# A change to a kernel

A Trainium2 kernel in raw Bass. Each change is traced through the code before it is run; then its result is given, and at the end why.

## The inputs

From the reference program:

~~~python
kernel_name = 'mk_xattn_seq_d2_seqx_r8_e5b3ff'
~~~

The reference program's inputs, by name, type and shape:

~~~text
x: float32 [8, 56, 256]
ctx_2048: float32 [8, 1500, 256]
mask_BxS2_bf1: bool [8, 1500]
L0_xattn_ln1_scale: float32 [256]
L0_xattn_ln1_offset: float32 [256]
L0_xattn_wq1: float32 [256, 2048]
L0_xattn_bq1: float32 [2048]
L0_xattn_wk1: float32 [256, 2048]
L0_xattn_bk1: float32 [2048]
L0_xattn_wv1: float32 [256, 2048]
L0_xattn_bv1: float32 [2048]
L0_xattn_wo1: float32 [2048, 256]
L0_xattn_bo1: float32 [256]
L0_xattn_bias_k1: float32 [1, 1, 16, 128]
L0_xattn_bias_v1: float32 [1, 1, 16, 128]
L0_xattn_ln2_scale: float32 [256]
L0_xattn_ln2_offset: float32 [256]
L0_xattn_wq2: float32 [256, 2048]
L0_xattn_bq2: float32 [2048]
L0_xattn_wk2: float32 [256, 2048]
L0_xattn_bk2: float32 [2048]
L0_xattn_wv2: float32 [256, 2048]
L0_xattn_bv2: float32 [2048]
L0_xattn_wo2: float32 [2048, 256]
L0_xattn_bo2: float32 [256]
L0_xattn_bias_k2: float32 [1, 1, 16, 128]
L0_xattn_bias_v2: float32 [1, 1, 16, 128]
L0_xattn_ln_mlp_scale: float32 [256]
L0_xattn_ln_mlp_offset: float32 [256]
L0_xattn_w_fc1: float32 [256, 1024]
L0_xattn_b_fc1: float32 [1024]
L0_xattn_w_fc2: float32 [1024, 256]
L0_xattn_b_fc2: float32 [256]
L1_xattn_Wq: float32 [256, 256]
L1_xattn_Wk: float32 [256, 256]
L1_xattn_Wv: float32 [256, 256]
L1_xattn_Wo: float32 [256, 256]
L1_xattn_ln_gamma: float32 [256]
L1_xattn_ln_beta: float32 [256]
L1_xattn_gate: float32 [1]
~~~

## The kernel

This version passes the check below. Parts that the changes do not touch are left out, as marked.

~~~python
from contextlib import ExitStack
import concourse.bass as bass
from concourse import mybir
ALU = mybir.AluOpType
ACT = mybir.ActivationFunctionType
F32 = mybir.dt.float32
F16 = mybir.dt.float16
BF16 = mybir.dt.bfloat16
U8 = mybir.dt.uint8
AX_X = mybir.AxisListType.X
B, Q, D, T, H, F = 8, 56, 256, 1500, 16, 1024
P = 128
DC = D // P
NQ = B * Q
R = H * Q
RT = R // P
NT = -(-T // P)
TC = NT * P
# ... lines 19 to 21 left out
NB = 3
# ... lines 23 to 28 left out
KA = D // H
HW = 4
NW = H // HW
WR = HW * Q
WC = HW * KA
# ... lines 34 to 39 left out
JP = NT // PIECES
# ... lines 41 to 43 left out
UNIT = 2 * D
EPS = 1e-5
QK_SCALE = KD ** -0.5 / W_SCALE ** 2
PROB_SCALE = 4096.0
UP = 2.0 ** 14
LAG = 2
# ... lines 50 to 55 stand in the diff
OFF = [sum(SPAN[:w]) for w in range(NW + 1)]
FIRST_TILE = [(w + 1) * WR // P - (1 if (w + 1) * WR % P == 0 else 0) for w in range(NW)]
LAST_WINDOW = [ws[-1] for ws in WINDOWS]
STEP = OFF[1] + WR - BASE[1]
assert all(OFF[w] + w * WR - BASE[w] == w * STEP for w in range(NW))
# ... lines 61 to 71 left out
def build(nc, x_t, ctx_nat, ctx_t, ctx_p, mask, pack, vrows, gate, wq, wk, wv, wo, wkv2, wq2, wo2, w1, w2, scratch, out):
    es = ExitStack()
    with es:
        def sb(name, shape, dt=F32):
            return es.enter_context(nc.sbuf_tensor(name, shape, dt))
        def sem(name):
            return es.enter_context(nc.semaphore(name))
# ... lines 79 to 89 left out
        at = 2 * NT * UNIT // 2
# ... lines 91 to 115 left out
        probT = arena.bitcast(F16).rearrange("p (x r) -> p x r", x=2 * NT)
        prob = sb("prob", [P, 2, T + 4])
        WSL = DC * HPC * P
        at = 4 * WSL
# ... lines 120 to 122 left out
        at = 4 * WSL
# ... lines 124 to 135 left out
        xT = sb("xT", [P, DC, NQ])
# ... lines 137 to 153 left out
        rsc = sb("rsc", [P, 4, 2])
# ... lines 155 to 160 left out
        at = 2 * NW * STEP
        qhl = flat[:, at:at + NW * NQ].bitcast(F16).rearrange("p (w s n) -> p w s n", w=NW, s=2)
# ... lines 163 to 165 left out
        aph = flat[:, at:at + 2 * TC].bitcast(F16).rearrange("p (i n) -> p i n", i=2)
# ... lines 167 to 169 left out
        wqa = spare[:, 2 * DC * UNIT:4 * DC * UNIT].bitcast(F32).rearrange("p (c w e) -> p c w e", c=DC, w=NW)
# ... lines 171 to 176 left out
        SC = es.enter_context(nc.psum_tensor("SC", [P, 6 * 512], F32))
        S = [SC[:, i * 512:(i + 1) * 512] for i in range(NB)]
        TB = [SC[:, i * 512:(i + 1) * 512] for i in (3, 4)]
        M = SC[:, 5 * 512:6 * 512]
        PV = [es.enter_context(nc.psum_tensor(f"PV{i}", [P, 512], F32)) for i in range(2)]
# ... lines 182 to 201 left out
        as_max = sem("as_max")
        as_exp = sem("as_exp")
        as_inv = sem("as_inv")
        as_scale = sem("as_scale")
        aph_hi = sem("aph_hi")
        aph_lo = sem("aph_lo")
        apth_full = [sem(f"apth_full{k}") for k in range(2)]
        aptl_full = [sem(f"aptl_full{k}") for k in range(2)]
        apv_done = sem("apv_done")
# ... lines 211 to 214 left out
        ew_mm = sem("ew_mm")
        y_ready = sem("y_ready")
        in_pack = sem("in_pack")
        w_full = [sem(f"w_full{k}") for k in range(4)]
# ... lines 219 to 224 stand in the diff
        bvd_ready = sem("bvd_ready")
        bvm_ready = sem("bvm_ready")
        mean_ready = sem("mean_ready")
        xc_ready = sem("xc_ready")
# ... lines 229 to 245 left out
        m_lo = sem("m_lo")
# ... lines 247 to 249 left out
        aq_mm = sem("aq_mm")
        aq_hi = sem("aq_hi")
        aq_lo = sem("aq_lo")
# ... lines 253 to 326 left out
        FIRST_MLP_UNIT = 8
        MLP_UNITS = [9, 10, 11, 12, 13, 14, 15]
        PRE_UNITS = NT + 4
        SLOT_UNITS = [(4, 5), (6,), (7, 8), (9, 10), (11,), (NT, NT + 1), (NT + 2, NT + 3)]
# ... lines 331 to 333 left out
        def slot_units(y):
            b, s = divmod(y, RT)
            return [NT * (b + 1) + j for j in SLOT_UNITS[s] if 0 <= y and NT * (b + 1) + j < NT * B]
        def at_slot(table, y):
            b, s = divmod(y, RT)
            if s not in table:
                return None
# ... lines 341 to 346 stand in the diff
        def unit_out(n, half):
            v, k = n % VSLOTS * UNIT, (VSLOTS + n % KSLOTS) * UNIT
            both = core16[:, v:v + 2 * (k - v)].rearrange("p (i n) -> p i n", i=2)[:, :, 0:UNIT]
            return both.rearrange("p i (h s d) -> p i h s d", h=H, s=2)[:, :, :, half, :]
        def unit_in(bank):
            return bank.rearrange("p (i h d) -> p i h d", i=2, h=H)
# ... lines 353 to 370 stand in the diff
        @block.sync
        def _(sp):
            def weights(lo, hi):
                for n in range(lo, hi):
# ... lines 375 to 400 left out
            def token_row(l, b):
                g = B * l + b
                if g > 1:
                    sp.wait_ge(score_ready, 3 * RT * (g - 1))
                sp.wait_ge(tok_ready, l + 1)
                for n in range(4):
                    part, i = divmod(n, 2)
                    sp.dma_start(tokrow[n:n + 1, b % 2, :].rearrange("p (h q) -> p h q", h=H),
                                 tok_hl[part * H:(part + 1) * H, i, b * Q:(b + 1) * Q]).then_inc(tokrow_full[b % 2], 16)
            def mask_load(b):
                if b > 0:
                    sp.wait_ge(mask_ready, b)
                sp.dma_start(mask8[:, :], mask[b:b + 1, :].broadcast_to([P, T])).then_inc(mask_full, 16)
            def turn_probs(t):
# ... lines 415 to 418 left out
                sp.dma_start_transpose(pT[:, i, 0:NT, :], ph[:, i, 0:TC]).then_inc(pth_full[i], 16)
                sp.wait_ge(ph_lo, t + 1)
                sp.dma_start_transpose(pT[:, i, NT:2 * NT, :], ph[:, i, TC:2 * TC]).then_inc(ptl_full[i], 16)
# ... lines 422 to 427 left out
            def loads(g, s):
# ... lines 429 to 435 left out
                if g == 2 * B - 1 and s == 3:
                    sp.wait_ge(pv_done, RT * g)
                    sp.dma_start(kvraw, wkv2.rearrange("p (c e) -> p c e", c=DC)).then_inc(in_kv, 16)
            def turn_keys(g):
                b, k = divmod(g, PIECES)
                sp.wait_ge(m_lo, 3 * g + 3)
                if b >= 2:
                    sp.wait_ge(as_score, RT * (b - 1))
# ... lines 444 to 446 left out
            def turn_audio(y):
                b, s = divmod(y, RT)
                i = y % 2
                sp.wait_ge(aph_hi, y + 1)
                if b > 0:
                    sp.wait_ge(apv_done, NW * (b - 1) + LAST_WINDOW[s] + 1)
                sp.dma_start_transpose(probT[:, 0:NT, s * P:(s + 1) * P], aph[:, i, 0:TC]).then_inc(apth_full[i], 16)
                sp.wait_ge(aph_lo, y + 1)
                sp.dma_start_transpose(probT[:, NT:2 * NT, s * P:(s + 1) * P], aph[:, i, TC:2 * TC])\
                    .then_inc(aptl_full[i], 16)
# ... lines 457 to 482 left out
            sp.dma_start(xT[:, :, :], x_t).then_inc(in_x, 16)
# ... lines 484 to 499 left out
            mask_load(0)
            sp.dma_start(wqa.rearrange("p c w e -> p (c w e)"), wq2).then_inc(in_qo, 16)
            sp.dma_start(woa.rearrange("p w e -> p (w e)"), wo2).then_inc(in_qo, 16)
# ... lines 503 to 513 stand in the diff
                if s == 1 and b + 1 < B:
                    mask_load(b + 1)
            for c in range(DC):
                sp.wait_ge(y_ready, c + 1)
                sp.dma_start(out[:, c, 0:EARLY], xT[:, c, 0:EARLY]).then_inc(out_done, 16)
            for c in range(DC):
                sp.wait_ge(y_ready, DC + c + 1)
                sp.dma_start(out[:, c, EARLY:NQ], xT[:, c, EARLY:NQ]).then_inc(out_done, 16)
            sp.wait_ge(out_done, 2 * 16 * DC)
        @block.gpsimd
        def _(pool):
# ... lines 525 to 552 left out
            def split(g, natural):
                l, b = divmod(g, B)
                par = g % 2
                if g >= 2:
                    if natural:
                        pool.wait_ge(pv_done, RT * (g - 1))
                    else:
                        pool.wait_ge(score_ready, 3 * RT * (g - 1))
                for k in range(PIECES):
# ... lines 562 to 564 left out
                    if natural:
                        src = stageN[:, k, :, :]
                        hi, lo = (nat[:, par, i, k * JP:(k + 1) * JP, :] for i in range(2))
                    else:
                        w = T * DC // PIECES
                        src = stageT[:, k, :]
                        hi, lo = (ctxT[:, par, i, k * w // T, (k * w) % T:(k * w) % T + w] for i in range(2))
# ... lines 572 to 575 left out
                    nc.gpsimd.tensor_tensor(lo, src, hi, ALU.subtract).then_inc(stage_free, 1)
            link(nc.gpsimd.memset(hm[:, :], 1.0))
            link(nc.gpsimd.affine_select(out=hm[:, :], in_=hm[:, :], compare_op=ALU.is_ge, fill=0.0, base=0,
                                         pattern=[[-2 * KA, HW]], channel_multiplier=1))
            nc.gpsimd.affine_select(out=hm[:, :], in_=hm[:, :], compare_op=ALU.is_ge, fill=0.0, base=2 * KA - 1,
                                    pattern=[[2 * KA, HW]], channel_multiplier=-1).then_inc(const_ready, 1)
            def split_audio(b, k):
                if b == 0:
                    pool.wait_ge(score_ready, 3 * RT * (2 * B - 1))
                else:
                    pool.wait_ge(m_mm, NT * (b - 1) + JP * (k + 1))
                pool.wait_ge(stage_full[k], 16 * slot_uses(2, b, False))
                if b >= 2:
                    between_tiles(RT * (b - 2) + 2 + k)
                hi, lo = (ctxA[:, i, k, :, :].rearrange("p c t -> p (c t)") for i in range(2))
                nc.gpsimd.tensor_copy(hi, stage[:, k, :]).then_inc(ta_hi, 1)
                pool.wait_ge(ta_hi, PIECES * b + k + 1)
                nc.gpsimd.tensor_tensor(lo, stage[:, k, :], hi, ALU.subtract).then_inc(stage_free, 1)
# ... lines 594 to 599 stand in the diff
                    between_tiles(RT * (b - 1) + h // 2)
                    ins = nc.gpsimd.tensor_scalar(rows[:, :, :, h * Q:(h + 1) * Q], q, hm[:, h:h + 1], None, ALU.mult)
                ins.then_inc(qbd_ready, 1)
            def between_tiles(y):
                pool.wait_ge(aph_lo, max(1, y))
            def spread_values(l):
# ... lines 606 to 608 left out
                for h in range(0, H, HPC):
                    ins = nc.gpsimd.tensor_tensor(bvm[:, h:h + HPC, :], bvd16[:, l, :].unsqueeze(1).broadcast_to([P, HPC, P]),
                                                  onehot[:, h:h + HPC].unsqueeze(2).broadcast_to([P, HPC, P]), ALU.mult)
# ... lines 612 to 629 left out
        def _(pe):
            def mm(o, a, c, start, stop, skip=False):
                return nc.tensor.matmul(o, a, c, start=start, stop=stop, skip_group_check=skip)
# ... lines 633 to 661 left out
            def weights_in(n, half=1):
                pe.wait_ge(w_lo, 2 * n + half + 1)
# ... lines 664 to 679 left out
            def query_projection(l):
                def query(h):
                    if h == 0:
                        if l > 0:
                            pe.wait_ge(q_lo, H * l - 1)
                        first_product(TB[0][:, 0:NQ], l, W_Q[l], KD).then_inc(q_mm, 1)
# ... lines 686 to 753 left out
            def weigh(l, x):
# ... lines 755 to 767 left out
                for j in range(NT):
                    w = width(j)
                    ins = mm(PV[i][:, 0:D], pT[0:w, i, NT + j, :], nat[0:w, par, 0, j, :], False, j == NT - 1)
                ins.then_inc(pv_done, 1)
            def attention(l):
                for x in range(1, TILES + LAG):
                    if x < TILES:
                        scores(l, x)
                    if x == TILES + LAG - 1:
                        pe.wait_ge(ptok_done, TILES * (l + 1))
                        nc.tensor.transpose(TB[0][0:TILES, 0:P], ptokc[:, :], ident[:, :]).then_inc(tok_turned, 1)
# ... lines 779 to 783 left out
            def unit(n, y):
                b, j = divmod(n, NT)
                k = j // JP
                if j % JP == 0:
# ... lines 788 to 798 stand in the diff
                for d in range(DC):
                    for ai, wi in PASSES:
                        ins = mm(unit_bank(n, y), ctxA[:, ai, k, d, j % JP * P:(j % JP + 1) * P], wkv[:, wi, d, :],
                                 i == 0, i == 3 * DC - 1)
                        i += 1
                ins.then_inc(m_mm, 1)
            def audio_scores(y):
                b, s = divmod(y, RT)
# ... lines 807 to 816 stand in the diff
                    o = SC[:, at:at + 512].rearrange("p (j t) -> p j t", t=P)
                    n, last = 0, 2 * len(WINDOWS[s]) - 1
                    for w in WINDOWS[s]:
                        r0 = OFF[w] + s * P - BASE[w]
                        for i in range(2):
                            ins = mm(o, qbd[:, b % 2, i, r0:r0 + P], kst[:, b % 2, c * TPB:(c + 1) * TPB, w, :],
                                     n == 0, n == last)
                            n += 1
                ins.then_inc(as_score, 1)
            def audio_average(b, w):
                n = NW * b + w
# ... lines 828 to 847 stand in the diff
                        audio_average(*at_slot(SLOT_WINDOWS, y))
                    for n in slot_units(y)[1:]:
                        unit(n, y)
                    if y == RT * B:
                        for m in range(DC):
# ... lines 853 to 858 stand in the diff
            def head(l, h):
                last = RT * (B - 1) + ((h + 1) * Q - 1) // P
                for i in range(2):
# ... lines 862 to 868 left out
                for c in range(DC):
                    w = weights_in(W_O[l] + h // HPC * 2, c).rearrange("p s (c n) -> p s c n", c=DC)
                    mm3(o, lambda i: w[:, i, c, j * KD:(j + 1) * KD], lambda i: qs16[:, :, i, c, h * Q:(h + 1) * Q],
                        c == 0, False)
            def output_projection(l):
                def token_value(h):
# ... lines 875 to 877 left out
                    mm(head_bank(h)[:, 0:NQ], bvm[:, h, :], ptok16, False, True).then_inc(ah_mm, 1)
# ... lines 879 to 892 left out
                for h in range(H):
# ... lines 894 to 905 left out
                    if l == 1 and h == H - 2:
                        pe.wait_ge(kv_centred, DC)
                        pe.wait_ge(wv2_ready, 1)
                        for w in range(NW):
                            for c in range(DC):
                                ins = mm(TB[0][:, w:w + 1], wv2[:, c, w * P:(w + 1) * P], col("beta", c), c == 0, c == DC - 1)
# ... lines 912 to 915 left out
            def mlp():
                def hidden(f):
# ... lines 918 to 921 left out
                    if f == 0:
                        first_product(TB[0][:, 0:NQ], 2, W_M, P).then_inc(f1_mm, 1)
                        return
                    for c in range(DC):
                        ins = mm3(TB[f % 2][:, 0:NQ], lambda i: w[:, i, c, j * P:(j + 1) * P],
                                  lambda i: hT[:, i, c, :], c == 0, c == DC - 1)
                    ins.then_inc(f1_mm, 1)
# ... lines 929 to 934 stand in the diff
                        if f == FC - 1 and c == 0:
                            ins.then_inc(f2_half, 1)
                    ins.then_inc(f2_mm, 1)
                hidden(0)
                hidden(1)
                unit(FIRST_MLP_UNIT, None)
# ... lines 941 to 954 left out
            query_projection(1)
            attention(1)
            output_projection(1)
# ... lines 958 to 969 stand in the diff
                pe.wait_ge(attn_ready, NW * (B - 1) + w + 1)
                for m in range(DC):
                    ins = mm((M, S[0])[m][:, 0:Q], woa[:, w, m * P:(m + 1) * P], attnT[:, w, EARLY:NQ], w == 0, w == NW - 1)
                    if w == NW - 1:
                        ins.then_inc(aw_mm, 1)
        @block.scalar
        def _(act):
# ... lines 977 to 995 left out
            def weights_high(i):
# ... lines 997 to 1001 left out
                nc.scalar.activation(hi, raw, ACT.Copy, scale=W_SCALE).then_inc(w_hi, 1)
            def query_projection(l):
                for h in range(H + 1):
# ... lines 1005 to 1016 left out
                    if h > 0:
                        for c in range(DC):
# ... lines 1019 to 1021 left out
                            nc.scalar.activation(o, key_bank(h - 1, c)[:, 0:NQ].rearrange("p (b q) -> p b q", b=B),
                                                 ACT.Copy, scale=QK_SCALE).then_inc(qp_hi, 1)
# ... lines 1024 to 1033 left out
            def probs_high(t):
# ... lines 1035 to 1038 left out
                nc.scalar.activation(ph[:, i, 0:T], prob[:, i, 0:T], ACT.Copy, scale=UP).then_inc(ph_hi, 1)
            def average_high(t):
# ... lines 1041 to 1045 left out
                nc.scalar.activation(av[:, i, 0:D], PV[i][:, 0:D], ACT.Copy, scale=rsc[:, t % 4, 1:2]).then_inc(av_hi, 1)
            def attention(l):
                for x in range(TILES + LAG + 1):
# ... lines 1049 to 1060 left out
                    if x == TILES + LAG - 1:
                        act.wait_ge(tok_turned, l + 1)
                        nc.scalar.activation(tokT, TB[0][0:TILES, 0:P], ACT.Copy).then_inc(tok_moved, 1)
# ... lines 1064 to 1067 left out
            def unit_high(n, y):
# ... lines 1069 to 1072 left out
                if n >= VSLOTS:
                    act.wait_ge(apv_done, NW * ((n - VSLOTS) // NT + 1))
                nc.scalar.activation(unit_out(n, 0), unit_in(unit_bank(n, y)), ACT.Copy, scale=rstd[:, n:n + 1])\
                    .then_inc(m_hi, 1)
            def audio_exponentiate(y):
                i = y % 2
# ... lines 1079 to 1084 stand in the diff
                if y >= 2:
                    act.wait_ge(apth_full[i], 16 * (y // 2))
                nc.scalar.activation(aph[:, i, 0:T], prob[:, i, 0:T], ACT.Copy, scale=rsc[:, y % 4, 1:2]).then_inc(aph_hi, 1)
            def pick_average(b, w):
                n = NW * b + w
                act.wait_ge(apv_done, n + 1)
                for h in range(HW):
                    own = slice(2 * KA * h, 2 * KA * (h + 1))
                    ins = nc.scalar.activation(attnT[own, w, b * Q:(b + 1) * Q], PV[w % 2][own, h * Q:(h + 1) * Q],
                                               ACT.Identity, scale=1.0 / PROB_SCALE, bias=vbias[own, w:w + 1])
                ins.then_inc(attn_ready, 1)
            def mask_row(b, par):
                act.wait_ge(mask_full, 16 * b + 16)
                nc.scalar.activation(maskb[:, par, :], mask8[:, :], ACT.Copy, accum_out=anym[:, 0:1])\
                    .then_inc(mask_sum, 1)
            def mask_addend(b, par):
# ... lines 1101 to 1117 stand in the diff
                        mask_row(b + 1, (b + 1) % 2)
                    if s == 5 and b + 1 < B:
                        mask_addend(b + 1, (b + 1) % 2)
            def output_projection(l):
                act.wait_ge(tok_in, 48 * (l + 1))
                nc.scalar.activation(ptok16, ptok, ACT.Copy, scale=TOK_SCALE).then_inc(ptok_hi, 1)
                for h in range(H):
# ... lines 1125 to 1129 left out
                    if l == 1 and h == 2:
                        act.wait_ge(ln_step, 4)
                        nc.scalar.activation(rstd[:, :], stt[:, 0, :], ACT.Sqrt, scale=W_SCALE ** 2, bias=epsc[:, 1:2])\
                            .then_inc(sd_ready, 1)
                    if l == 1 and h == 4:
                        for c in range(DC):
                            act.wait_ge(kv_centred, c + 1)
                            nc.scalar.activation(wkv[:, 0, c, :], kvg[:, c, :], ACT.Copy, scale=W_SCALE).then_inc(kv_hi, 1)
                    if l == 1 and h == H - 1:
                        act.wait_ge(vb_mm, 1)
                        nc.scalar.activation(vbias[:, :], TB[0][:, 0:NW], ACT.Copy, scale=0.5).then_inc(vb_ready, 1)
# ... lines 1141 to 1157 left out
            for f in range(FC):
# ... lines 1159 to 1161 left out
                nc.scalar.activation(hid[:, f % 2, :], TB[f % 2][:, 0:NQ], ACT.Gelu, scale=1.0 / W_SCALE,
                                     bias=col("b_fc1", f)).then_inc(f1_act, 1)
                if f == 1:
                    unit_high(FIRST_MLP_UNIT, None)
# ... lines 1166 to 1169 left out
                if f == 2:
                    mask_row(0, 0)
                if f == 4:
                    mask_addend(0, 0)
# ... lines 1174 to 1183 stand in the diff
            def layer_norm(n, fill=lambda at: None):
                dve.wait_ge(mean_ready, n + 1)
                for c in range(DC):
                    ins = nc.vector.tensor_tensor(xc[:, c, :], xT[:, c, :], S[2][:, 0:NQ], ALU.subtract)
# ... lines 1188 to 1198 left out
                for c in range(DC):
                    nc.vector.scalar_tensor_tensor(xc[:, c, :], xc[:, c, :], col(f"ln_scale{n}", c), rs,
                                                   ALU.mult, ALU.mult).then_inc(xn_ready, 1)
                for c in range(DC):
                    dve.wait_ge(h_hi, DC * n + c + 1)
                    nc.vector.scalar_tensor_tensor(hT[:, 1, c, :], xc[:, c, :], col(f"ln_offset{n}", c),
                                                   hT[:, 0, c, :], ALU.add, ALU.subtract).then_inc(h_ready, 1)
                fill(2)
            def weights_low(i):
                dve.wait_ge(w_hi, i + 1)
                raw, hi, lo = split_of(i)
                nc.vector.scalar_tensor_tensor(lo, raw, W_SCALE, hi, ALU.mult, ALU.subtract).then_inc(w_lo, 1)
            def head_low(h, bank, ready, n, bias, done):
                dve.wait_ge(ready, n)
                nc.vector.scalar_tensor_tensor(hring[:, h % 4, 1, :], bank[:, 0:NQ], bias, hring[:, h % 4, 0, :],
                                               ALU.add, ALU.subtract).then_inc(done, 1)
            def query_projection(l):
                for h in range(H + 1):
# ... lines 1217 to 1220 left out
                    if h == H:
                        dve.wait_ge(tok_hi, l + 1)
                        nc.vector.scalar_tensor_tensor(tok_hl[:, 1, :], M[0:2 * H, 0:NQ], QK_SCALE, tok_hl[:, 0, :],
                                                       ALU.mult, ALU.subtract).then_inc(tok_ready, 1)
                    if h > 0:
                        for c in range(DC):
                            n = DC * (H * l + h - 1) + c
                            dve.wait_ge(qp_hi, n + 1)
                            hi, lo = (qs16[:, :, i, c, (h - 1) * Q:h * Q] for i in range(2))
                            nc.vector.scalar_tensor_tensor(
                                lo, key_bank(h - 1, c)[:, 0:NQ].rearrange("p (b q) -> p b q", b=B), QK_SCALE, hi,
                                ALU.mult, ALU.subtract).then_inc(qp_lo, 1)
# ... lines 1233 to 1236 left out
            def average_low(t):
                i = t % 2
                dve.wait_ge(av_hi, t + 1)
                nc.vector.scalar_tensor_tensor(av[:, i, D:2 * D], PV[i][:, 0:D], rsc[:, t % 4, 1:2], av[:, i, 0:D],
                                               ALU.mult, ALU.subtract).then_inc(av_lo, 1)
# ... lines 1242 to 1254 left out
            def output_projection(l):
                dve.wait_ge(ptok_hi, l + 1)
                r = TOK_ROWS[2]
                nc.vector.scalar_tensor_tensor(ptok16[r:r + H, :], ptok[r:r + H, :], TOK_SCALE, ptok16[r:r + H, :],
                                               ALU.mult, ALU.subtract).then_inc(ptok_ready, 1)
                for h in range(H):
# ... lines 1261 to 1276 left out
                    if l == 1 and h == 2:
                        dve.wait_ge(kv_mean, 1)
                        for c in range(DC):
                            nc.vector.tensor_tensor(kvg[:, c, :], kvg[:, c, :], TB[0], ALU.subtract).then_inc(kv_centred, 1)
                    if l == 1 and h == 5:
                        for c in range(DC):
                            dve.wait_ge(kv_hi, c + 1)
                            nc.vector.scalar_tensor_tensor(wkv[:, 1, c, :], kvg[:, c, :], W_SCALE, wkv[:, 0, c, :],
                                                           ALU.mult, ALU.subtract).then_inc(kv_lo, 1)
                    if h + 6 < 4 * WCH + 4:
                        weights_low(2 * W_O[l] + h + 6)
            def maximum(t, c):
                w = CW + 1 if c == NB - 1 else CW
# ... lines 1290 to 1292 left out
            def audio_minimum(y):
                b, i = y // RT, y % 2
                dve.wait_ge(as_score, y + 1)
                nc.vector.tensor_tensor_reduce(
                    out=prob[:, i, 0:T], in0=scores_of(y), in1=maskb[:, b % 2, :], scale=1.0, scalar=3.0e38,
                    op0=ALU.add, op1=ALU.min, accum_out=mx3[:, i, 0:1]).then_inc(as_max, 1)
            def audio_scale(y):
                dve.wait_ge(as_exp, y + 1)
                nc.vector.reciprocal(rsc[:, y % 4, 0:1], sum3[:, y % 2, 0:1]).then_inc(as_inv, 1)
# ... lines 1302 to 1307 stand in the diff
                if y >= 2:
                    dve.wait_ge(aptl_full[i], 16 * (y // 2))
                nc.vector.scalar_tensor_tensor(aph[:, i, TC:TC + T], prob[:, i, 0:T], rsc[:, y % 4, 1:2], aph[:, i, 0:T],
                                               ALU.mult, ALU.subtract).then_inc(aph_lo, 1)
            def row_maximum(t):
                i = t % 2
                dve.wait_ge(max_part, 3 * t + 3)
                nc.vector.tensor_reduce(nmax[:, i, :], mx3[:, i, 0:NB], AX_X, ALU.max, negate=True)\
                    .then_inc(negmax_ready, 1)
            def total(t):
                dve.wait_ge(exp_done, 3 * t + 3)
                nc.vector.tensor_reduce(rsum[:, t % 2, 0:1], sum3[:, t % 2, 0:NB], AX_X, ALU.add).then_inc(sum_ready, 1)
            def inverse(t):
                dve.wait_ge(sum_ready, t + 1)
                nc.vector.reciprocal(rsc[:, t % 4, 0:1], rsum[:, t % 2, 0:1]).then_inc(rinv_ready, 1)
            def scales(t):
                dve.wait_ge(rinv_ready, t + 1)
                nc.vector.tensor_scalar(rsc[:, t % 4, 1:2], rsc[:, t % 4, 0:1], 1.0 / UP, None, ALU.mult)\
                    .then_inc(scale_ready, 1)
                nc.vector.tensor_tensor(ptokc[:, t % TILES:t % TILES + 1], prob[:, t % 2, T:T + 1], rsc[:, t % 4, 0:1],
                                        ALU.mult).then_inc(ptok_done, 1)
            def probs_low(t):
# ... lines 1330 to 1333 left out
                nc.vector.scalar_tensor_tensor(ph[:, i, TC:TC + T], prob[:, i, 0:T], UP, ph[:, i, 0:T],
                                               ALU.mult, ALU.subtract).then_inc(ph_lo, 1)
            def unit_low(n, y):
                dve.wait_ge(m_hi, n + 1)
                hi, lo, src = unit_out(n, 0), unit_out(n, 1), unit_in(unit_bank(n, y))
# ... lines 1339 to 1341 left out
                ins.then_inc(m_lo, 1)
# ... lines 1343 to 1393 left out
            def add_output(l):
                dve.wait_ge(x_biased, l + 1)
                for c in range(DC):
# ... lines 1397 to 1400 left out
                    nc.vector.scalar_tensor_tensor(xT[:, c, :], PV[c][:, 0:NQ], W_SCALE ** -2, xT[:, c, :],
                                                   ALU.mult, ALU.add).then_inc(x_ready, 1)
            def add_audio(banks, ready, n0, n1):
                dve.wait_ge(tg_ready, 1)
                for c in range(DC):
# ... lines 1406 to 1411 stand in the diff
                    if b < B:
# ... lines 1413 to 1426 stand in the diff
                        mask_term_of(b + 1)
            dve.wait_ge(in_pack, 32)
            for l in range(2):
                a, c = PACK["bias_k", l], PACK["bk", l]
                ins = nc.vector.tensor_tensor(bkd[:, l, :], pk[:, a:a + H], pk[:, c:c + H], ALU.subtract)
            nc.vector.tensor_tensor(bvd[:, :, :], vr[:, :, 0, :], vr[:, :, 1, :], ALU.subtract).then_inc(bd_step, 1)
            dve.wait_ge(bd_step, 1)
            nc.vector.tensor_scalar(bkd16[:, :, 0, :], bkd[:, :, :], W_SCALE, None, ALU.mult)
            nc.vector.tensor_scalar(bvd16[:, :, :], bvd[:, :, :], W_SCALE / TOK_SCALE, None, ALU.mult)\
                .then_inc(bd_step, 1)
            dve.wait_ge(bd_step, 2)
            nc.vector.scalar_tensor_tensor(bkd16[:, :, 1, :], bkd[:, :, :], W_SCALE, bkd16[:, :, 0, :],
                                           ALU.mult, ALU.subtract).then_inc(bkd_ready, 1)
            r = TOK_ROWS[1]
            nc.vector.scalar_tensor_tensor(bvd16[r:r + H, :, :], bvd[r:r + H, :, :], W_SCALE / TOK_SCALE,
                                           bvd16[r:r + H, :, :], ALU.mult, ALU.subtract).then_inc(bvd_ready, 1)
# ... lines 1443 to 1465 left out
            for f in range(FC):
# ... lines 1467 to 1471 left out
                nc.vector.tensor_tensor(hring[:, f % 4, 1, :], hid[:, f % 2, :], hring[:, f % 4, 0, :],
                                        ALU.subtract).then_inc(f1_lo, 1)
                if f == 1:
                    unit_low(FIRST_MLP_UNIT, None)
# ... lines 1476 to 1483 left out
                if f == 5:
                    for w in range(NW):
                        lo, hi = w * WR - BASE[w], (w + 1) * WR - BASE[w]
                        for c0, c1 in ((0, lo), (hi, SPAN[w])):
# ... lines 1488 to 1491 left out
            for c in range(DC):
                if c == 0:
                    dve.wait_ge(f2_half, 1)
                else:
# ... lines 1496 to 1507 stand in the diff
                ins.then_inc(qbd_ready, 1)
            audio_attention()
            add_audio((M, S[0]), aw_mm, EARLY, NQ)
_L0 = "L0_xattn_"
_L1 = "L1_xattn_"
def kernel(**inputs):
# ... lines 1514 to 1517 left out
    by_partition = lambda v: v.reshape(-1, P).T
# ... lines 1519 to 1573 left out
~~~

## The check

Each version is built for the chip and then run in the instruction-level simulator with its race detector on. The run must end, and the outputs must be finite and agree with the reference within bounds. A version can fail by a data race, a semaphore race, a deadlock, NaN or inf, wrong values, a read of memory that it has not written, or a refusal by the build. The simulator fills memory that was never written with NaN and refuses most reads of bytes that still belong to an earlier tile.

## Change 1, to the kernel above

~~~diff
--- before.py
+++ after.py
@@ -50,6 +50,8 @@
 MASKED = 1e30
 FC = F // P
 EARLY = (B - 1) * Q
+LATER = (B - 1) * Q
+ALONE = RT * (B - 1) - 1
 WINDOWS = [sorted({r // WR for r in (s * P, s * P + P - 1)}) for s in range(RT)]
 BASE = [w * WR // P * P for w in range(NW)]
 SPAN = [-(-(w + 1) * WR // P) * P - BASE[w] for w in range(NW)]
@@ -219,6 +221,7 @@
         stage_full = [sem(f"stage_full{k}") for k in range(4)]
         stage_free = sem("stage_free")
         mask_full = sem("mask_full")
+        half_full = [sem(f"half_full{i}") for i in range(2)]
         mask_ready = sem("mask_ready")
         const_ready = sem("const_ready")
         bkd_ready = sem("bkd_ready")
@@ -341,6 +344,8 @@
             back, w = table[s]
             return (b + back, w) if 0 <= b + back < B else None
         def unit_bank(n, y):
+            if n < FIRST_MLP_UNIT:
+                return (M, S[1], PV[0][:, :], PV[1][:, :])[n % 4]
             if n < PRE_UNITS:
                 return (M, S[1])[n % 2]
             return (TB + [M])[n % NB]
@@ -353,18 +358,22 @@
         def values(n, w):
             v = n % VSLOTS * UNIT
             return core16[:, v + w * P:v + (w + 1) * P]
+        def score_at(y):
+            return NB * 512 if y >= ALONE and (y - ALONE) % 2 == 0 else 0
         def scores_of(y):
-            return SC[:, 0:T]
+            return SC[:, score_at(y):score_at(y) + T]
         def col(name, c):
             a = PACK[name] + c
             return pk[:, a:a + 1]
         SETS = ((S[0], S[1], S[2]), (TB[0], TB[1], M))
+        QUERY_BANKS = (PV[1], TB[0], TB[1], PV[1])
         def head_bank(h):
             return (S[0], S[1], S[2], TB[1], M)[h % (HEADS_AHEAD + 1)]
         def key_bank(h, c):
             if h == H - 2:
                 return TB[c]
             return PV[c] if h % 2 else S[c]
+        HALVES = ((0, NT // 2 * P), (NT // 2 * P, T))
         def width(c):
             return LAST if c == NT - 1 else P
         block = es.enter_context(nc.Block())
@@ -503,11 +512,22 @@
             weights(W_O[1] + 4, len(chunks))
             for g in range(PIECES):
                 turn_keys(g)
+            def turn_last():
+                y, s, i = RT * B - 1, RT - 1, (RT * B - 1) % 2
+                half = NT // 2
+                sp.wait_ge(apv_done, NW * (B - 2) + LAST_WINDOW[s] + 1)
+                for n, lo in ((0, 0), (1, 0), (0, NT), (1, NT)):
+                    sp.wait_ge(aph_lo if lo else aph_hi, y + n + 1)
+                    j = lo + n * half
+                    sp.dma_start_transpose(probT[:, j:j + half, s * P:(s + 1) * P], aph[:, i, j * P:(j + half) * P])\
+                        .then_inc(half_full[1 if lo else 0] if n else (aptl_full if lo else apth_full)[i], 16)
             for y in range(RT * B + 1):
                 b, s = divmod(y, RT)
                 if s in SLOT_KEYS and b + 1 < B:
                     turn_keys(PIECES * (b + 1) + SLOT_KEYS[s])
-                if y > 0:
+                if y == RT * B:
+                    turn_last()
+                elif y > 0:
                     turn_audio(y - 1)
                 if s < PIECES and b + 2 < B:
                     piece(2, b + 2, s, False)
@@ -594,6 +614,8 @@
             def spread_queries(b):
                 if b >= 2:
                     pool.wait_ge(as_score, RT * (b - 1))
+                else:
+                    pool.wait_ge(aq_lo, 1 + NW)
                 rows = qbd[:, b % 2, :, :].rearrange("p s (w n) -> p s w n", w=NW)
                 q = qhl[:, :, :, b * Q:(b + 1) * Q].rearrange("p w s q -> p s w q")
                 for h in range(HW):
@@ -788,11 +810,13 @@
                     pe.wait_ge(stage_free, 16 * B + PIECES * b + k + 1)
                 if n == 0:
                     pe.wait_ge(kv_lo, DC)
-                if n < PRE_UNITS and n >= 2:
+                if 4 <= n < FIRST_MLP_UNIT:
+                    pe.wait_ge(m_lo, n - 3)
+                if FIRST_MLP_UNIT <= n < PRE_UNITS:
                     pe.wait_ge(m_lo, n - 1)
                 if n == PRE_UNITS:
                     pe.wait_ge(m_lo, PRE_UNITS)
-                    pe.wait_ge(aq_lo, NW)
+                    pe.wait_ge(aq_lo, 1 + NW)
                 if n >= PRE_UNITS + NB:
                     pe.wait_ge(m_lo, n - 2)
                 i = 0
@@ -807,10 +831,14 @@
                 pe.wait_ge(qbd_ready, WINDOWS[s][-1] + 1 if b == 0 else NW + b)
                 if y == 0:
                     pe.wait_ge(m_lo, PRE_UNITS)
+                elif y < ALONE:
+                    pe.wait_ge(as_max, y)
                 else:
-                    pe.wait_ge(as_max, y)
+                    pe.wait_ge(as_max, y - 1)
+                if y == ALONE:
+                    pe.wait_ge(m_lo, NT * B)
                 for c in range(NB):
-                    at = c * 512
+                    at = score_at(y) + c * 512
                     if s == 0:
                         for k in range(c, c + 2):
                             pe.wait_ge(kt_full[k % 2], 16 * (PIECES // 2 * b + k // 2 + 1))
@@ -828,20 +856,33 @@
                 y = RT * b + FIRST_TILE[w]
                 if n >= 2:
                     pe.wait_ge(attn_ready, n - 1)
+                else:
+                    pe.wait_ge(aq_lo, 1 + NW)
                 if w == 0:
                     pe.wait_ge(m_lo, NT * (b + 1))
                 for i in range(2):
                     for k in range(2):
                         pe.wait_ge((apth_full, aptl_full)[i][k], 16 * ((y + 2 - k) // 2))
+                    if n == NW * B - 1:
+                        pe.wait_ge(half_full[i], 16)
                     for j in range(NT):
                         r = width(j)
                         ins = mm(PV[w % 2][:, 0:WR], values(NT * b + j, w)[0:r, :],
                                  probT[0:r, i * NT + j, w * WR:(w + 1) * WR], j == 0 and i == 0, j == NT - 1 and i == 1)
                 ins.then_inc(apv_done, 1)
+            def later_queries():
+                for w in range(NW):
+                    if w == NW - 1:
+                        pe.wait_ge(aq_lo, 2)
+                    for c in range(DC):
+                        ins = mm(QUERY_BANKS[w][:, 0:LATER], wqa[:, c, w, :], xT[:, c, Q:NQ], c == 0, c == DC - 1)
+                    ins.then_inc(aq_mm, 1)
             def audio_attention():
                 for y in range(RT * B + 3):
                     if y < RT * B:
                         audio_scores(y)
+                    if y == 0:
+                        later_queries()
                     for n in slot_units(y)[0:1]:
                         unit(n, y)
                     if at_slot(SLOT_WINDOWS, y):
@@ -853,6 +894,7 @@
                             early_output(m)
             def early_output(m):
                 pe.wait_ge(attn_ready, NW * (B - 1))
+                pe.wait_ge(as_max, RT * B)
                 for w in range(NW):
                     ins = mm(TB[m][:, 0:EARLY], woa[:, w, m * P:(m + 1) * P], attnT[:, w, 0:EARLY], w == 0, w == NW - 1)
                 ins.then_inc(ew_mm, 1)
@@ -929,6 +971,8 @@
                 def out(f):
                     w = weights_in(W_M + f // 4 * 2 + 1).rearrange("p s (j n) -> p s j n", j=4)
                     pe.wait_ge(f1_lo, f + 1)
+                    if f == 0:
+                        pe.wait_ge(m_lo, FIRST_MLP_UNIT)
                     for c in range(DC):
                         ins = mm3(PV[c][:, 0:NQ], lambda i: w[:, i, f % 4, c * P:(c + 1) * P],
                                   lambda i: hring[:, f % 4, i, :], f == 0, f == FC - 1)
@@ -958,12 +1002,11 @@
             layer_norm(2, ln_units)
             mlp()
             pe.wait_ge(in_qo, 32)
-            banks = PV + TB
             for w in range(NW):
                 for c in range(DC):
                     pe.wait_ge(x_ready, 2 * DC + c + 1)
-                    ins = mm(banks[w][:, 0:NQ], wqa[:, c, w, :], xT[:, c, :], c == 0, c == DC - 1)
-                ins.then_inc(aq_mm, 1)
+                    ins = mm(PV[0][:, w * Q:(w + 1) * Q], wqa[:, c, w, :], xT[:, c, 0:Q], c == 0, c == DC - 1)
+            ins.then_inc(aq_mm, 1)
             audio_attention()
             pe.wait_ge(as_max, RT * B)
             for w in range(NW):
@@ -1079,6 +1122,13 @@
                 act.wait_ge(as_max, y + 1)
                 nc.scalar.activation(prob[:, i, 0:T], prob[:, i, 0:T], ACT.Exp, scale=-1.0, bias=mx3[:, i, 0:1],
                                      accum_out=sum3[:, i, 0:1]).then_inc(as_exp, 1)
+            def last_high():
+                y, i = RT * B - 1, (RT * B - 1) % 2
+                act.wait_ge(as_scale, y + 1)
+                act.wait_ge(apth_full[i], 16 * (y // 2))
+                for a, e in HALVES:
+                    nc.scalar.activation(aph[:, i, a:e], prob[:, i, a:e], ACT.Copy, scale=rsc[:, y % 4, 1:2])\
+                        .then_inc(aph_hi, 1)
             def audio_high(y):
                 i = y % 2
                 act.wait_ge(as_scale, y + 1)
@@ -1101,17 +1151,26 @@
                 act.wait_ge(mask_term, 4 * b + 4)
                 nc.scalar.activation(maskb[:, par, :], mask8[:, :], ACT.Identity, scale=-MASKED,
                                      bias=anym[:, 3:4]).then_inc(mask_ready, 1)
+            def later_queries():
+                for w in range(NW):
+                    act.wait_ge(aq_mm, w + 2)
+                    nc.scalar.activation(qhl[:, w, 0, Q:NQ], QUERY_BANKS[w][:, 0:LATER], ACT.Copy, scale=-KA ** -0.5)\
+                        .then_inc(aq_hi, 1)
             def audio_attention():
                 for y in range(RT * B + 4):
                     b, s = divmod(y, RT)
-                    if 0 < y <= RT * B:
+                    if 0 < y < RT * B:
                         audio_high(y - 1)
+                    if y == RT * B:
+                        last_high()
                     for n in slot_units(y - 1)[1:]:
                         unit_high(n, y)
                     if at_slot(SLOT_PICKS, y):
                         pick_average(*at_slot(SLOT_PICKS, y))
                     if b < B:
                         audio_exponentiate(y)
+                    if y == 0:
+                        later_queries()
                     for n in slot_units(y)[0:1]:
                         unit_high(n, y)
                     if s == 3 and b + 1 < B:
@@ -1174,10 +1233,9 @@
             act.wait_ge(in_gate, 16)
             nc.scalar.activation(tg[:, 1:2], tg[:, 0:1], ACT.Tanh).then_inc(tg_ready, 1)
             table(ACT.Exp)
-            banks = PV + TB
-            for w in range(NW):
-                act.wait_ge(aq_mm, w + 1)
-                nc.scalar.activation(qhl[:, w, 0, :], banks[w][:, 0:NQ], ACT.Copy, scale=-KA ** -0.5).then_inc(aq_hi, 1)
+            act.wait_ge(aq_mm, 1)
+            nc.scalar.activation(qhl[:, :, 0, 0:Q], PV[0][:, 0:WR].rearrange("p (w q) -> p w q", w=NW), ACT.Copy,
+                                 scale=-KA ** -0.5).then_inc(aq_hi, 1)
             audio_attention()
         @block.vector
         def _(dve):
@@ -1302,6 +1360,13 @@
                 dve.wait_ge(as_inv, y + 1)
                 nc.vector.tensor_scalar(rsc[:, y % 4, 1:2], rsc[:, y % 4, 0:1], PROB_SCALE, None, ALU.mult)\
                     .then_inc(as_scale, 1)
+            def last_low():
+                y, i = RT * B - 1, (RT * B - 1) % 2
+                dve.wait_ge(aptl_full[i], 16 * (y // 2))
+                for n, (a, e) in enumerate(HALVES):
+                    dve.wait_ge(aph_hi, y + n + 1)
+                    nc.vector.scalar_tensor_tensor(aph[:, i, TC + a:TC + e], prob[:, i, a:e], rsc[:, y % 4, 1:2],
+                                                   aph[:, i, a:e], ALU.mult, ALU.subtract).then_inc(aph_lo, 1)
             def audio_low(y):
                 i = y % 2
                 dve.wait_ge(aph_hi, y + 1)
@@ -1406,6 +1471,11 @@
                     dve.wait_ge(ready, c + 1)
                     nc.vector.scalar_tensor_tensor(xT[:, c, n0:n1], banks[c][:, 0:n1 - n0], tg[:, 1:2], xT[:, c, n0:n1],
                                                    ALU.mult, ALU.add).then_inc(y_ready, 1)
+            def later_queries():
+                for w in range(NW):
+                    dve.wait_ge(aq_hi, w + 2)
+                    nc.vector.scalar_tensor_tensor(qhl[:, w, 1, Q:NQ], QUERY_BANKS[w][:, 0:LATER], -KA ** -0.5,
+                                                   qhl[:, w, 0, Q:NQ], ALU.mult, ALU.subtract).then_inc(aq_lo, 1)
             def audio_attention():
                 for y in range(RT * B + 1):
                     b, s = divmod(y, RT)
@@ -1413,14 +1483,18 @@
                         if s == 0:
                             dve.wait_ge(mask_ready, b + 1)
                         audio_minimum(y)
-                    if 0 < y <= RT * B:
+                    if 0 < y < RT * B:
                         audio_low(y - 1)
+                    if y == RT * B:
+                        last_low()
                     if y == RT * B:
                         add_audio(TB, ew_mm, 0, EARLY)
                     for n in slot_units(y - 1)[1:]:
                         unit_low(n, y)
                     if b < B:
                         audio_scale(y)
+                    if y == 0:
+                        later_queries()
                     for n in slot_units(y)[0:1]:
                         unit_low(n, y)
                     if s == 4 and b + 1 < B:
@@ -1496,12 +1570,11 @@
                     dve.wait_ge(f2_mm, FC)
                 nc.vector.scalar_tensor_tensor(xT[:, c, :], PV[c][:, 0:NQ], 1.0 / W_SCALE, xT[:, c, :],
                                                ALU.mult, ALU.add).then_inc(x_ready, 1)
-            banks = PV + TB
+            dve.wait_ge(aq_hi, 1)
+            nc.vector.scalar_tensor_tensor(qhl[:, :, 1, 0:Q], PV[0][:, 0:WR].rearrange("p (w q) -> p w q", w=NW),
+                                           -KA ** -0.5, qhl[:, :, 0, 0:Q], ALU.mult, ALU.subtract).then_inc(aq_lo, 1)
+            dve.wait_ge(aq_lo, 1)
             for w in range(NW):
-                dve.wait_ge(aq_hi, w + 1)
-                nc.vector.scalar_tensor_tensor(qhl[:, w, 1, :], banks[w][:, 0:NQ], -KA ** -0.5, qhl[:, w, 0, :],
-                                               ALU.mult, ALU.subtract).then_inc(aq_lo, 1)
-                dve.wait_ge(aq_lo, w + 1)
                 for h in range(HW):
                     c0 = OFF[w] + (HW * w + h) * Q - BASE[w]
                     ins = nc.vector.tensor_scalar(qbd[:, 0, :, c0:c0 + Q], qhl[:, w, :, 0:Q], hm[:, h:h + 1], None, ALU.mult)
~~~

### Trace

1. The hunks, in order:
- Constants LATER=7·56=392 and ALONE=7·7−1=48.
- New semaphores half_full[0..1].
- unit_bank: units 0 to 7 rotate over M, S[1], PV[0], PV[1].
- score_at: even y≥48 use columns 1536 on (TB0, TB1, M). QUERY_BANKS and HALVES=(0,768),(768,1500).
- sync: turn_last, four transposes.
- Pool: spread_queries(1) waits aq_lo≥5.
- PE: unit waits, score waits, average waits, later_queries, early_output as_max wait, out(0) m_lo wait, batch-0 queries into PV[0].
- ACT: last_high, later_queries, one batch-0 copy.
- DVE: last_low, later_queries, one batch-0 subtraction.

2. Early units. Unit 4 writes M again and waits `pe.wait_ge(m_lo, n - 3)` = 1, so unit 0 was read. Unit 7 (PV[1]) waits 4, covering unit 3. Unit 8 (M, by n%2) waits m_lo≥7, covering unit 4; unit 9 (S[1]) waits 8, covering unit 5. Reader functions use the same unit_bank, and m_lo comes after m_hi, so both readers are covered.

3. Do units 2 and 3 collide with what PV held? add_output(1) reads `PV[c][:, 0:NQ]` on DVE and increments x_ready. Units 2 and 3 wait on no m_lo. Their placement in ln_units and the PE layer_norm is left out; the mean of layer 2 needs xT, hence x_ready, and a fill after it would be ordered. Nothing printed shows a fill before it. This rests on unseen lines and is not counted as a fault.

4. Leaving PV: the MLP's out(0) writes both PV banks with start. `pe.wait_ge(m_lo, FIRST_MLP_UNIT)` = 8 means units 0 to 7 are fully read. Unit 8 is the first in the MLP, so no unit behind out(0) is needed for the count.

5. Batch-0 queries. At w=0, c=0 PE waits x_ready≥5, that is, DVE has finished reading PV[0] for c=0. Four groups go to columns 0–55, 56–111, 112–167, 168–223. Each group's start clears the bank's bits, yet each group ends with its c=1 matmul before the next starts; the Trainium skill's PSUM page says bits are cleared, not data, so finished columns survive. One increment on the last matmul: aq_mm=1, and matmuls complete in order. ACT waits 1 and writes qhl[:, :, 0, 0:56], shape [128,4,56] on both sides; DVE waits aq_hi 1, writes the low half, aq_lo=1, and waits for it before filling qbd. DVE has one PSUM tensor input. Sound.

6. Later queries on PE, after scores(0). w=0 uses PV[1]: x_ready≥6 was waited, so the MLP reader is done. w=1 uses TB0 and w=2 TB1: their last readers are ACT's Gelu for f=6, 7, and out(f) waited f1_lo for each. w=3 reuses PV[1] after `pe.wait_ge(aq_lo, 2)`: increment 1 is batch 0, increment 2 is w=0's DVE read. aq_mm runs 2, 3, 4, 5; ACT waits w+2; aq_hi likewise; DVE waits w+2; final aq_lo=5. All increments of each semaphore come from one engine.

7. Could this order deadlock? PE's w=3 needs DVE's w=0, which follows audio_minimum(0) and audio_scale(0). Those need scores(0), already issued, and ACT's exponentiate(0), which precedes ACT's later_queries. The chain runs forward. unit(16) comes afterwards on PE and on both readers.

8. Reuse of the query banks. Unit 16 (16%3=1, TB1) waits m_lo≥16 and aq_lo≥5; units 17 and 18 follow on PE. Averages n=0 and n=1 (PV[0], PV[1]) wait aq_lo≥5; n≥2 uses attn_ready. Pool's read of qhl for b=1 waits 5; for b≥2 it runs later in the same queue. wqa and xT[:, c, Q:NQ] are now read later; xT is next written by add_audio after ew_mm. Whether wqa's slice of `spare` is reused early lies in lines left out.

9. Score banks from y=48. y=47 is in banks 0–2, with as_max≥47. y=48 goes to banks 3–5, columns 1536 to 3071, and waits as_max≥47 plus m_lo≥96. Is 96 reached? For b=6, slot 4 gives unit 95 at y=46; slots 5 and 6 give 96 and above, which are dropped. Its readers run in their y=46 turn, needing nothing from scores(48). y=49 (banks 0–2) waits as_max≥48, so tile 47 is read. y=50 waits 49, so tile 48 is read. y=55 (banks 0–2) waits 54, so tile 53 is read. DVE reads [1536,3036), inside the tensor.

10. Does the look-ahead break kst or qbd? Their refills wait as_score, which counts PE completion, so they stay tied to the real reader.

11. early_output writes TB at y=56. Tile 54 was in TB; `pe.wait_ge(as_max, RT * B)` = 56 covers it, and audio_minimum(55) precedes DVE's add_audio. The final projection into M and S[0] follows as_max≥56 as well. At DVE y=56, last_low needs aptl_full[1]≥432 and ACT's last_high, which needs apth_full[1]≥432 and as_scale 56 from y=55; both 432 counts come from tile 53's transposes. No cycle.

12. Last tile, y=55, i=1. last_high waits apth_full[1]≥16·27, so tile 53's transpose has read aph; it writes [0,768) then [768,1500), making aph_hi 56, 57. last_low waits aptl_full[1]≥432, then 56 and 57; aph_lo becomes 56, 57. rsc is ordered through ACT's as_scale wait.

13. turn_last: j=0, 6, 12, 18; sources 0–767, 768–1535, 1536–2303, 2304–3071, matching TC=1536. Waits: aph_hi 56, 57, aph_lo 56, 57. Columns 1500–1535 of the tail are bytes the former whole transpose also took, and width(j) drops them from the product. Destination slots wait apv_done≥24+3+1=28, the count turn_audio(55) would compute. All four stay on the SP stream, so the two-stream transpose hazard in the Trainium skill's DMA page does not arise.

14. Is any reader of the second halves unguarded? apth_full[1] ends at 28·16=448, from the first half only. Window 3 covers rows 672–895; window 2 ends at 671, and tile 55 starts at 768, so only n=31 reads it. It waits k=0: 16·28, k=1: 16·28, and half_full[i]≥16. With i=0 for hi and i=1 for lo, this matches `half_full[1 if lo else 0]`. Each half_full has one DMA, so the full 16 cannot be mixed.

15. Forecast: no fault appears in the printed lines. The riskiest new access is the second use of PV[1] in later_queries, closed by `pe.wait_ge(aq_lo, 2)`; beside it, banks 3–5 at y=48 are closed by `pe.wait_ge(m_lo, NT * B)`. What remains uncertain is where units 2 and 3 enter PV, in unprinted lines. A pass is expected.

Verdict before the run: it passes the check (chance of passing: 80 in 100).

### Result

The version passed the check.

## Why change 1 passed

A near version failed with a semaphore race:

~~~text
SemaphoreRace: PE (I-13361) waits for semaphore $126 apth_full1 >= 448, which can be met by SP (I-1739) (incremented it to 448) and also by SP (I-1741) (incremented it to 464): on hardware the wait may pass after either.
~~~

From that version to this one:

~~~diff
--- before.py
+++ after.py
@@ -222,4 +222,5 @@
         stage_free = sem("stage_free")
         mask_full = sem("mask_full")
+        half_full = [sem(f"half_full{i}") for i in range(2)]
         mask_ready = sem("mask_ready")
         const_ready = sem("const_ready")
@@ -520,5 +521,5 @@
                     j = lo + n * half
                     sp.dma_start_transpose(probT[:, j:j + half, s * P:(s + 1) * P], aph[:, i, j * P:(j + half) * P])\
-                        .then_inc((aptl_full if lo else apth_full)[i], 16)
+                        .then_inc(half_full[1 if lo else 0] if n else (aptl_full if lo else apth_full)[i], 16)
             for y in range(RT * B + 1):
                 b, s = divmod(y, RT)
@@ -864,5 +865,5 @@
                         pe.wait_ge((apth_full, aptl_full)[i][k], 16 * ((y + 2 - k) // 2))
                     if n == NW * B - 1:
-                        pe.wait_ge((apth_full, aptl_full)[i][(RT * B - 1) % 2], 16 * (RT * B // 2 + 1))
+                        pe.wait_ge(half_full[i], 16)
                     for j in range(NT):
                         r = width(j)
~~~

The place most likely to break is the split last transpose. `turn_last` issues two transposes into each of the high and low parts of probT, while `audio_average` for n=31 still waits `16 * ((y + 2 - k) // 2)` on `apth_full` and `aptl_full`. With y=55 that is 16·28=448 for k=1, and tiles 1, 3, …, 55 are 28 increments.

In the near version both halves incremented `(aptl_full if lo else apth_full)[i]`, so `apth_full1` ran to 448 and then 464. PE (I-13361) waited for 448, and the message names SP (I-1739) and SP (I-1741) as able to meet it. The rule, one wait met by different unordered increments, comes from the message. The Trainium skill's DMA page agrees: a later DMA's early engine completions can fill the count of an earlier one sharing its semaphore.

In this version the second halves go to `half_full[1 if lo else 0] if n`, and n=31 adds `pe.wait_ge(half_full[i], 16)`. Each `half_full` has one DMA, and `apth_full1` ends at 448. The near version also waited for 464, which needs both halves, so stale data there is unlikely; chip behaviour is not run.

The trace in hindsight. The forecast was right. Step 14 decided it: it counted 28·16=448 on `apth_full[1]`, found n=31 the only reader of tile 55, and matched `half_full` to hi and lo with one DMA each. Recounting 392, 48, 28, 432, 448 and unit 95 at y=46 agrees with the code.

Step 3 (units 2 and 3 entering PV) and the `wqa` remark in step 8 rested on left-out lines; the pass settles both for the simulator only.

To carry over. When a DMA is split into two that a consumer awaits together, check whether both increment a semaphore on which some wait still names the count the first one reaches, with the second ordered after neither that wait nor the first; here a separate semaphore for the second half kept each wait tied to one increment.
